# A change to a kernel

A Trainium2 kernel in Tile. Each change is traced through the code before it is run; then its result is given, and at the end why.

## The inputs

The reference program's inputs, by name, type and shape:

~~~text
x: float32 [16, 512, 512]
ctx_768: float32 [16, 120, 384]
g_xattn: float32 [1]
g_ffn: float32 [1]
L0_xattn_Wq: float32 [512, 512]
L0_xattn_bq: float32 [512]
L0_xattn_Wk: float32 [384, 512]
L0_xattn_bk: float32 [512]
L0_xattn_Wv: float32 [384, 512]
L0_xattn_bv: float32 [512]
L0_xattn_Wo: float32 [512, 512]
L0_xattn_bo: float32 [512]
L0_ffn_weight_q: int8 [512, 512]
L0_ffn_weight_scale: float32 [512]
L0_ffn_bias: float32 [512]
~~~

## The kernel

This version passes the check below.

~~~python
from contextlib import ExitStack
import concourse.bass as bass
import concourse.tile as tile
from concourse import mybir, bass_isa
from concourse.masks import make_identity
from concourse._compat import with_exitstack
FP = mybir.dt.float32
HP = mybir.dt.float16
I8 = mybir.dt.int8
I32 = mybir.dt.int32
AF = mybir.ActivationFunctionType
ALU = mybir.AluOpType
AX = mybir.AxisListType
PSUM = bass.MemoryType.PSUM
B, S, D, DC, KV = 16, 512, 512, 384, 120
NS = S // 128
NJ = 4
NG = 4
CQ = D // 128
CK = DC // 128
MAGIC = 12582912.0
MSH = 2.0 ** -15
EXPMASK = 0x7F800000
@with_exitstack
def flamingo(ctx, tc, x, y, g_x, g_f, Wq, bq, Wk, bk, Wv, bv, Wo, bo, w8, wsc, fb, out):
    nc = tc.nc
    act, dve, pool, pe, sp = nc.scalar, nc.vector, nc.gpsimd, nc.tensor, nc.sync
    cp = ctx.enter_context(tc.tile_pool(name="const", bufs=1))
    xp = ctx.enter_context(tc.tile_pool(name="xp", bufs=4))
    fp = ctx.enter_context(tc.tile_pool(name="fp", bufs=2))
    ffp = ctx.enter_context(tc.tile_pool(name="ffp", bufs=4))
    hp = ctx.enter_context(tc.tile_pool(name="hp", bufs=1))
    qsp = ctx.enter_context(tc.tile_pool(name="qsp", bufs=6))
    pp = ctx.enter_context(tc.tile_pool(name="pp", bufs=4))
    op = ctx.enter_context(tc.tile_pool(name="op", bufs=4))
    sm = ctx.enter_context(tc.tile_pool(name="sm", bufs=3))
    ps_s = ctx.enter_context(tc.tile_pool(name="ps_s", bufs=1, space=PSUM))
    ps_o = ctx.enter_context(tc.tile_pool(name="ps_o", bufs=1, space=PSUM))
    ps_g = ctx.enter_context(tc.tile_pool(name="ps_g", bufs=4, space=PSUM))
    x_v = x.rearrange("b (p s) d -> b p s d", s=NS)
    o_v = out.rearrange("b (p s) d -> b p s d", s=NS)
    xt = {}
    def load_x(b):
        xt[b] = xp.tile([128, NS, D], FP, tag="x", name=f"x{b}")
        sp.dma_start(out=xt[b], in_=x_v[b])
    load_x(0)
    wf_q = [pp.tile([128, 2, D], FP, tag="P", name=f"wfq{i}") for i in range(2)]
    for i in range(2):
        act.dma_start(out=wf_q[i], in_=Wq[256 * i : 256 * i + 256, :].rearrange("(c p) n -> p c n", p=128))
    bias3 = cp.tile([128, 3, NJ], FP)
    for i, v in enumerate((bq, bk, bv)):
        act.dma_start(out=bias3[:, i, :], in_=v.rearrange("(j p) -> p j", p=128))
    gates = cp.tile([128, 2], FP)
    act.dma_start(out=gates[:, 0:1], in_=g_x.partition_broadcast(128))
    act.dma_start(out=gates[:, 1:2], in_=g_f.partition_broadcast(128))
    tg = cp.tile([128, 2], FP)
    act.activation(tg, gates, AF.Tanh)
    eps = cp.tile([128, 1], FP)
    pool.memset(eps, 1e-5)
    magic = cp.tile([128, 1], FP)
    pool.memset(magic, MAGIC)
    ident = cp.tile([128, 128], HP)
    make_identity(nc, ident)
    sel = cp.tile([KV, NG, 32], FP)
    pool.memset(sel, 0.0)
    for g in range(NG):
        pool.memset(sel[:, g].rearrange("p (a b) -> p a b", b=NG)[:, :, g : g + 1], 1.0)
    ks = [cp.tile([97, NG, NJ, KV], HP, name=f"ks{i}") for i in range(2)]
    kd = [cp.tile([128, NJ, NG, KV], HP, name=f"kd{i}") for i in range(2)]
    yhl = cp.tile([128, 2, DC], HP)
    for i in range(2):
        pool.memset(ks[i][96:97], -(2.0 ** 15))
        pool.memset(kd[i], 0.0)
    pool.memset(yhl, 0.0)
    stat = cp.tile([128, 8], FP)
    sall = cp.tile([128, 8], FP)
    part = cp.tile([128, 8], FP)
    def amax(dst, src, ax):
        dve.tensor_reduce(dst, src, ax, ALU.max, apply_absolute_value=True)
    for i in range(2):
        amax(part[:, i : i + 1], wf_q[i], AX.XY)
    dve.tensor_tensor(stat[:, 0:1], part[:, 0:1], part[:, 1:2], ALU.max)
    amax(stat[:, 1:2], bias3[:, 0, :], AX.X)
    pool.partition_all_reduce(sall[:, 0:2], stat[:, 0:2], 128, bass_isa.ReduceOp.max)
    def pow2(dst, src):
        dve.tensor_scalar(dst, src, 1e-12, None, ALU.max)
        dve.tensor_single_scalar(dst.bitcast(I32), dst.bitcast(I32), EXPMASK, ALU.bitwise_and)
    tq = cp.tile([128, 1], FP)
    dve.scalar_tensor_tensor(tq, sall[:, 1:2], 1.0 / 512, sall[:, 0:1], ALU.mult, ALU.add)
    p_q = cp.tile([128, 1], FP)
    pow2(p_q, tq)
    s_q = cp.tile([128, 1], FP)
    dve.reciprocal(s_q, p_q)
    dve.tensor_scalar(s_q, s_q, 8.0, None, ALU.mult)
    bq4 = cp.tile([128, NJ], FP)
    dve.tensor_scalar(bq4, bias3[:, 0, :], s_q, 4.0, ALU.mult, ALU.mult)
    w_q = cp.tile([128, 2, CQ, D], HP)
    w_k = cp.tile([128, 2, CK, D], HP)
    w_v = cp.tile([128, 2, CK, D], HP)
    w_o = cp.tile([128, 2, CQ, D], HP)
    def split(wt, c0, n, src, s):
        act.activation(wt[:, 0, c0 : c0 + n, :], src, AF.Copy, scale=s)
        dve.scalar_tensor_tensor(
            wt[:, 1, c0 : c0 + n, :], src, s, wt[:, 0, c0 : c0 + n, :], ALU.mult, ALU.subtract
        )
    for i in range(2):
        split(w_q, 2 * i, 2, wf_q[i], s_q)
    y_f = y.rearrange("b k d -> (b k d)").rearrange("(p f) -> p f", p=128)
    NYF = B * KV * DC // 128
    yp = cp.tile([128, 6], FP)
    for i in range(6):
        yt = qsp.tile([128, NYF // 6], FP, tag="qs", name=f"ys{i}")
        sp.dma_start(out=yt, in_=y_f[:, i * (NYF // 6) : (i + 1) * (NYF // 6)])
        amax(yp[:, i : i + 1], yt, AX.X)
    amax(stat[:, 7:8], yp, AX.X)
    def load_k(w, nm):
        ts = [pp.tile([128, 2, D], FP, tag="P", name=f"wf{nm}{i}") for i in range(2)]
        act.dma_start(out=ts[0], in_=w[0:256, :].rearrange("(c p) n -> p c n", p=128))
        act.dma_start(out=ts[1][:, 0:1, :], in_=w[256:384, :].rearrange("(c p) n -> p c n", p=128))
        return ts
    wf_k = load_k(Wk, "k")
    wf_v = load_k(Wv, "v")
    for i, ts in ((2, wf_k), (4, wf_v)):
        amax(part[:, i : i + 1], ts[0], AX.XY)
        amax(part[:, i + 1 : i + 2], ts[1][:, 0, :], AX.X)
        dve.tensor_tensor(stat[:, i : i + 1], part[:, i : i + 1], part[:, i + 1 : i + 2], ALU.max)
    amax(stat[:, 3:4], bias3[:, 1, :], AX.X)
    amax(stat[:, 5:6], bias3[:, 2, :], AX.X)
    wf_o = [hp.tile([128, 2, D], FP, tag=t, name=f"wfo{i}") for i, t in enumerate(("oh", "ol"))]
    for j in range(NJ):
        for i in range(2):
            act.dma_start(
                out=wf_o[i][32 * j : 32 * j + 32],
                in_=Wo[128 * j + 64 * i : 128 * j + 64 * i + 64, :].rearrange("(g d) n -> d g n", d=32),
            )
    for i in range(2):
        amax(part[:, i : i + 1], wf_o[i], AX.XY)
    dve.tensor_tensor(stat[:, 6:7], part[:, 0:1], part[:, 1:2], ALU.max)
    pool.partition_all_reduce(sall[:, 2:8], stat[:, 2:8], 128, bass_isa.ReduceOp.max)
    pv = cp.tile([128, 6], FP)
    dve.tensor_scalar(pv[:, 0:1], sall[:, 2:3], 1e-12, None, ALU.max)
    dve.tensor_scalar(pv[:, 1:2], sall[:, 4:5], 1e-12, None, ALU.max)
    dve.tensor_scalar(pv[:, 2:4], sall[:, 6:8], 1e-12, None, ALU.max)
    ay = cp.tile([128, 1], FP)
    dve.tensor_scalar(ay, sall[:, 7:8], float(DC), None, ALU.mult)
    dve.scalar_tensor_tensor(pv[:, 4:5], sall[:, 2:3], ay, sall[:, 3:4], ALU.mult, ALU.add)
    dve.scalar_tensor_tensor(pv[:, 5:6], sall[:, 4:5], ay, sall[:, 5:6], ALU.mult, ALU.add)
    pow2(pv, pv)
    iv = cp.tile([128, 6], FP)
    dve.reciprocal(iv, pv)
    s8 = cp.tile([128, 4], FP)
    dve.tensor_scalar(s8, iv[:, 0:4], 8.0, None, ALU.mult)
    s_y = s8[:, 3:4]
    py64 = cp.tile([128, 1], FP)
    dve.tensor_scalar(py64, pv[:, 3:4], 1.0 / 64, None, ALU.mult)
    s_k = cp.tile([128, 1], FP)
    dve.tensor_scalar(s_k, iv[:, 4:5], 2.0 ** 9, None, ALU.mult)
    c_k = cp.tile([128, 1], FP)
    dve.scalar_tensor_tensor(c_k, pv[:, 0:1], py64, s_k, ALU.mult, ALU.mult)
    c_v = cp.tile([128, 1], FP)
    dve.tensor_tensor(c_v, pv[:, 1:2], py64, ALU.mult)
    bks = cp.tile([128, NJ], FP)
    dve.tensor_scalar(bks, bias3[:, 1, :], s_k, None, ALU.mult)
    s_o = cp.tile([128, 1], FP)
    dve.tensor_scalar(s_o, iv[:, 5:6], 2.0 ** 13, None, ALU.mult)
    c_o = cp.tile([128, 1], FP)
    dve.scalar_tensor_tensor(c_o, pv[:, 5:6], 2.0 ** -16, pv[:, 2:3], ALU.mult, ALU.mult)
    dve.tensor_tensor(c_o, c_o, tg[:, 0:1], ALU.mult)
    e_s = cp.tile([128, 1], FP)
    dve.scalar_tensor_tensor(e_s, pv[:, 4:5], (32.0 ** -0.5) / (32.0 * 512.0), p_q, ALU.mult, ALU.mult)
    split(w_k, 0, 2, wf_k[0], s8[:, 0:1])
    split(w_k, 2, 1, wf_k[1][:, 0:1, :], s8[:, 0:1])
    split(w_v, 0, 2, wf_v[0], s8[:, 1:2])
    split(w_v, 2, 1, wf_v[1][:, 0:1, :], s8[:, 1:2])
    for i in range(2):
        split(w_o, 2 * i, 2, wf_o[i], s8[:, 2:3])
    bvb = cp.tile([KV, D], FP)
    act.dma_start(out=bvb, in_=bv.partition_broadcast(KV))
    bob = cp.tile([128, D], FP)
    act.dma_start(out=bob, in_=bo.partition_broadcast(128))
    wsg = cp.tile([128, D], FP)
    act.dma_start(out=wsg, in_=wsc.partition_broadcast(128))
    fbb = cp.tile([128, D], FP)
    act.dma_start(out=fbb, in_=fb.partition_broadcast(128))
    dve.tensor_scalar(bob, bob, tg[:, 0:1], None, ALU.mult)
    dve.tensor_scalar(wsg, wsg, tg[:, 1:2], None, ALU.mult)
    dve.tensor_scalar(fbb, fbb, tg[:, 1:2], None, ALU.mult)
    w8t = pp.tile([128, CQ * D // 4], I32, tag="P", name="w8t")
    act.dma_start(out=w8t.rearrange("p (c n) -> p c n", c=CQ), in_=w8.rearrange("(c p) n -> p c n", p=128))
    w8h = pp.tile([128, CQ * D], HP, tag="P", name="w8h")
    pool.tensor_copy(w8h, w8t.bitcast(I8))
    w_f = cp.tile([128, CQ * CQ, 128], HP)
    sp.dma_start_transpose(w_f, w8h)
    w_fv = w_f.rearrange("p (o i) n -> p i o n", i=CQ)
    def rstd_of(mv, tagp):
        ve = sm.tile([128, NS], FP, tag=tagp + "ve")
        pool.tensor_scalar(ve, mv[:, :, 1], 1e-5, None, ALU.add)
        lg = sm.tile([128, NS], FP, tag=tagp + "lg")
        act.activation(lg, mv[:, :, 1], AF.Ln, bias=eps)
        r0 = sm.tile([128, NS], FP, tag=tagp + "r0")
        act.activation(r0, lg, AF.Exp, scale=-0.5)
        t = sm.tile([128, NS], FP, tag=tagp + "t")
        pool.tensor_tensor(t, r0, r0, ALU.mult)
        pool.tensor_tensor(t, t, ve, ALU.mult)
        pool.tensor_scalar(t, t, -0.5, 1.5, ALU.mult, ALU.add)
        return r0, t
    xT = {}
    def stage_A(b):
        st = sm.tile([128, NS, 6], FP, tag="st1", name="st1")
        mv = sm.tile([128, NS, 2], FP, tag="mv1", name="mv1")
        r4 = sm.tile([128, NS], FP, tag="r4", name="r4")
        box = {}
        items = []
        def stats(s):
            def f():
                dve.bn_stats(st[:, s, :], xt[b][:, s, :])
                dve.bn_aggr(mv[:, s, :], st[:, s, :])
            return f
        def scal():
            for k in ("xh", "xl"):
                box[k] = hp.tile([128, NS, D], HP, tag=k, name=k)
            r0, t = rstd_of(mv, "a")
            dve.scalar_tensor_tensor(r4, r0, 4.0, t, ALU.mult, ALU.mult)
        def norm(s):
            def f():
                xf = ffp.tile([128, D], FP, tag="f", name="xf")
                dve.tensor_scalar(
                    xf, xt[b][:, s, :], mv[:, s, 0:1], r4[:, s : s + 1], ALU.subtract, ALU.mult
                )
                xh, xl = box["xh"], box["xl"]
                act.activation(xh[:, s, :], xf, AF.Copy)
                pool.tensor_tensor(xl[:, s, :], xf, xh[:, s, :], ALU.subtract)
                pool.tensor_tensor(xt[b][:, s, :], xt[b][:, s, :], bob, ALU.add)
            return f
        def tr():
            t = [hp.tile([128, NS * CQ, 128], HP, tag=f"xT{i}", name=f"xT{i}") for i in range(2)]
            sp.dma_start_transpose(t[0], box["xh"].rearrange("p s d -> p (s d)"))
            sp.dma_start_transpose(t[1], box["xl"].rearrange("p s d -> p (s d)"))
            xT[b] = [v.rearrange("d (s c) p -> d c s p", c=CQ) for v in t]
        for s in range(NS):
            items.append((b - 1.55 + 0.05 * s, stats(s)))
        items.append((b - 1.36, scal))
        for s in range(NS):
            items.append((b - 1.34 + 0.08 * s, norm(s)))
        items.append((b - 1.0, tr))
        return items
    V = {}
    kst = {}
    def stage_K(b):
        i = b % 2
        def ld():
            yt = hp.tile([KV, DC], FP, tag="y", name="yt")
            sp.dma_start(out=yt, in_=y[b])
            kst["y", b] = yt
        def sp_():
            yt = kst["y", b]
            act.activation(yhl[0:KV, 0, :], yt, AF.Copy, scale=s_y[0:KV])
            dve.scalar_tensor_tensor(
                yhl[0:KV, 1, :], yt, s_y[0:KV], yhl[0:KV, 0, :], ALU.mult, ALU.subtract
            )
            yT = hp.tile([128, 2, CK, 128], HP, tag="yT", name="yT")
            sp.dma_start_transpose(
                yT.rearrange("d h c p -> d (h c) p"), yhl.rearrange("p h d -> p (h d)")
            )
            kst["yT", b] = yT
        def kproj():
            yT = kst["yT", b]
            pk = ps_g.tile([128, NJ, KV], FP, tag="g", name="pk")
            for j in range(NJ):
                n = 0
                for c in range(CK):
                    for (wi, yi) in ((0, 0), (0, 1), (1, 0)):
                        pe.matmul(
                            pk[:, j, :], w_k[:, wi, c, 128 * j : 128 * j + 128], yT[:, yi, c, 0:KV],
                            start=n == 0, stop=n == 3 * CK - 1,
                        )
                        n += 1
            kf = hp.tile([128, NJ, KV], FP, tag="kf", name="kf")
            dve.scalar_tensor_tensor(
                kf, pk, c_k, bks.unsqueeze(2).to_broadcast([128, NJ, KV]), ALU.mult, ALU.add
            )
            kh = hp.tile([128, NJ, KV], HP, tag="kh", name="kh")
            act.activation(kh, kf, AF.Copy)
            kl = hp.tile([128, NJ, KV], HP, tag="kl", name="kl")
            pool.tensor_tensor(kl, kf, kh, ALU.subtract)
            for g in range(NG):
                r = slice(32 * g, 32 * g + 32)
                sp.dma_start(out=kd[i][r, :, g, :], in_=kh[r])
                sp.dma_start(out=ks[i][0:32, g], in_=kh[r])
                sp.dma_start(out=ks[i][32:64, g], in_=kh[r])
                sp.dma_start(out=ks[i][64:96, g], in_=kl[r])
        def vproj():
            yT = kst["yT", b]
            pvv = ps_g.tile([KV, D], FP, tag="g", name="pvv")
            n = 0
            for c in range(CK):
                for (yi, wi) in ((0, 0), (0, 1), (1, 0)):
                    pe.matmul(
                        pvv, yT[:, yi, c, 0:KV], w_v[:, wi, c, :], start=n == 0, stop=n == 3 * CK - 1
                    )
                    n += 1
            V[b] = fp.tile([KV, D], FP, tag="V", name="V")
            dve.scalar_tensor_tensor(V[b], pvv, c_v[0:KV], bvb, ALU.mult, ALU.add)
        return [(b - 2.0, ld), (b - 1.5, sp_), (b - 1.05, kproj), (b - 0.3, vproj)]
    QS = {}
    qhl = {}
    def stage_Q(b):
        items = []
        qh = fp.tile([128, NJ, S], HP, tag="qh", name="qh")
        ql = hp.tile([128, NJ, S], HP, tag="xl", name="ql")
        qhl[b] = qh
        def proj(j):
            def f():
                pq = ps_g.tile([128, S], FP, tag="g", name="pq")
                n = 0
                for c in range(CQ):
                    for (wi, xi) in ((0, 0), (0, 1), (1, 0)):
                        pe.matmul(
                            pq.rearrange("p (s t) -> p s t", t=128),
                            w_q[:, wi, c, 128 * j : 128 * j + 128], xT[b][xi][:, c],
                            start=n == 0, stop=n == 3 * CQ - 1,
                        )
                        n += 1
                act.activation(qh[:, j, :], pq, AF.Identity, bias=bq4[:, j : j + 1])
                dve.scalar_tensor_tensor(
                    ql[:, j, :], pq, bq4[:, j : j + 1], qh[:, j, :], ALU.add, ALU.subtract
                )
            return f
        def stack():
            for g in range(NG):
                t = qsp.tile([97, NJ, S], HP, tag="qs", name=f"qs{b}_{g}")
                QS[b, g] = t
                r = slice(32 * g, 32 * g + 32)
                sp.dma_start(out=t[0:32], in_=qh[r])
                sp.dma_start(out=t[32:64], in_=ql[r])
                sp.dma_start(out=t[64:96], in_=qh[r])
        for j in range(NJ):
            items.append((b - 0.9 + 0.14 * j, proj(j)))
        items.append((b - 0.45, stack))
        return items
    def stage_C(b):
        i = b % 2
        items = []
        M = sm.tile([128, NS, NG, NJ], FP, tag="M", name="M")
        def mx(j, s):
            def f():
                pm = ps_g.tile([128, NG, KV], FP, tag="g", name="pm")
                pe.matmul(
                    pm, qhl[b][:, j, 128 * s : 128 * s + 128], kd[i][:, j], start=True, stop=True
                )
                dve.tensor_reduce(M[:, s, :, j], pm, AX.X, ALU.max)
            return f
        def row():
            Mh = sm.tile([128, NS, NG * NJ], HP, tag="Mh", name="Mh")
            dve.tensor_scalar(Mh, M.rearrange("p s g j -> p s (g j)"), MSH, None, ALU.mult)
            pmt = ps_g.tile([16, S], FP, tag="g", name="pmt")
            for s in range(NS):
                pe.matmul(pmt[:, 128 * s : 128 * s + 128], Mh[:, s, :], ident, start=True, stop=True)
            mT = hp.tile([16, S], HP, tag="mT", name="mT")
            act.activation(mT, pmt, AF.Copy)
            for g in range(NG):
                sp.dma_start(out=QS[b, g][96:97], in_=mT[4 * g : 4 * g + 4, :])
        for j in range(NJ):
            for s in range(NS):
                items.append((b - 0.7 + 0.14 * j + 0.03 * s, mx(j, s)))
        items.append((b - 0.1, row))
        return items
    den = {}
    Ou = {}
    OT = {}
    def stage_D(b):
        i = b % 2
        items = []
        P = {}
        def sc(g, h):
            def f():
                pss = ps_s.tile([KV, 2, S], FP, tag="s", name="pss")
                for k in range(2):
                    j = 2 * h + k
                    pe.matmul(pss[:, k, :], ks[i][:, g, j, :], QS[b, g][:, j, :], start=True, stop=True)
                P[g, h] = pp.tile([KV, 2, S], FP, tag="P", name="P")
                act.activation(P[g, h], pss, AF.Exp, scale=e_s[0:KV])
            return f
        def av(g):
            def f():
                if g == 0:
                    den[b] = ps_o.tile([128, S], FP, tag="den", name="den")
                po = ps_o.tile([128, S], FP, tag="o", name="po")
                for j in range(NJ):
                    r = slice(32 * j, 32 * j + 32)
                    pe.matmul(po[r], V[b][:, 128 * j + 32 * g : 128 * j + 32 * g + 32],
                              P[g, j // 2][:, j % 2, :], start=True, stop=True,
                              tile_position=(0, 32 * j))
                for j in range(NJ):
                    r = slice(32 * j, 32 * j + 32)
                    pe.matmul(den[b][r], sel[:, g, :], P[g, j // 2][:, j % 2, :],
                              start=g == 0, stop=g == NG - 1, tile_position=(0, 32 * j))
                Ou[b, g] = op.tile([128, S], FP, tag="ou", name="ou")
                act.activation(Ou[b, g], po, AF.Copy, scale=s_o)
            return f
        def rec():
            rc = hp.tile([128, S], FP, tag="rc", name="rc")
            dve.reciprocal(rc, den[b])
            Ou[b, "rc"] = rc
            OT[b] = [hp.tile([128, NG, S], HP, tag=t, name=t) for t in ("oh", "ol")]
        def fin(g):
            def f():
                R = ffp.tile([128, D], FP, tag="f", name="R")
                dve.stream_shuffle(R, Ou[b, "rc"], [g] * 32)
                o = Ou[b, g]
                pool.tensor_tensor(o, o, R, ALU.mult)
                act.activation(OT[b][0][:, g, :], o, AF.Copy)
                pool.tensor_tensor(OT[b][1][:, g, :], o, OT[b][0][:, g, :], ALU.subtract)
            return f
        for g in range(NG):
            for h in range(2):
                items.append((b + 0.24 * g + 0.12 * h, sc(g, h)))
            items.append((b + 0.24 * g + 0.25, av(g)))
        items.append((b + 1.0, rec))
        for g in range(NG):
            items.append((b + 1.02 + 0.04 * g, fin(g)))
        return items
    def stage_W(b):
        items = []
        st = sm.tile([128, NS, 6], FP, tag="st2", name="st2")
        mv = sm.tile([128, NS, 2], FP, tag="mv2", name="mv2")
        am = sm.tile([128, NS], FP, tag="am", name="am")
        nm = sm.tile([128, NS], FP, tag="nm", name="nm")
        xs = sm.tile([128, NS], FP, tag="xs", name="xs")
        qs = sm.tile([128, NS], FP, tag="qsc", name="qsc")
        xc = hp.tile([128, NS, D], FP, tag="xc", name="xc")
        box = {}
        def wo(s):
            def f():
                pw = ps_g.tile([128, D], FP, tag="g", name="pw")
                n = 0
                for g in range(NG):
                    for (oi, wi) in ((0, 0), (0, 1), (1, 0)):
                        pe.matmul(pw, OT[b][oi][:, g, 128 * s : 128 * s + 128], w_o[:, wi, g, :],
                                  start=n == 0, stop=n == 3 * NG - 1)
                        n += 1
                x1 = xt[b][:, s, :]
                dve.scalar_tensor_tensor(x1, pw, c_o, x1, ALU.mult, ALU.add)
                dve.bn_stats(st[:, s, :], x1)
                dve.bn_aggr(mv[:, s, :], st[:, s, :])
                pool.tensor_scalar(nm[:, s : s + 1], mv[:, s, 0:1], -1.0, None, ALU.mult)
                act.activation(xc[:, s, :], x1, AF.Identity, bias=nm[:, s : s + 1])
                amax(am[:, s : s + 1], xc[:, s, :], AX.X)
                pool.tensor_tensor(x1, x1, fbb, ALU.add)
            return f
        def scal():
            box["q"] = hp.tile([128, NS, D], HP, tag="xT0", name="xq")
            r0, t = rstd_of(mv, "w")
            r = sm.tile([128, NS], FP, tag="r2", name="r2")
            pool.tensor_tensor(r, r0, t, ALU.mult)
            a = sm.tile([128, NS], FP, tag="a2", name="a2")
            pool.tensor_tensor(a, am, r, ALU.mult)
            dve.tensor_scalar(a, a, 1e-6, None, ALU.max)
            pool.tensor_scalar(xs, a, 1.0 / 127.0, None, ALU.mult)
            ra = sm.tile([128, NS], FP, tag="ra", name="ra")
            dve.reciprocal(ra, a)
            dve.scalar_tensor_tensor(qs, ra, 127.0, r, ALU.mult, ALU.mult)
        def quant(s):
            def f():
                act.activation(xc[:, s, :], xc[:, s, :], AF.Identity, bias=magic, scale=qs[:, s : s + 1])
                dve.tensor_scalar(box["q"][:, s, :], xc[:, s, :], MAGIC, None, ALU.subtract)
            return f
        def tr():
            box["T"] = hp.tile([128, NS * CQ, 128], HP, tag="xqT", name="xqT")
            sp.dma_start_transpose(box["T"], box["q"].rearrange("p s d -> p (s d)"))
        def ffn(s):
            def f():
                pf = ps_g.tile([128, D], FP, tag="g", name="pf")
                for c in range(CQ):
                    pe.matmul(pf.rearrange("p (o n) -> p o n", n=128), box["T"][:, s * CQ + c, :],
                              w_fv[:, c], start=c == 0, stop=c == CQ - 1)
                t = ffp.tile([128, D], FP, tag="f", name="t")
                dve.scalar_tensor_tensor(t, pf, xs[:, s : s + 1], wsg, ALU.mult, ALU.mult)
                pool.tensor_tensor(xt[b][:, s, :], xt[b][:, s, :], t, ALU.add)
            return f
        def store():
            sp.dma_start(out=o_v[b], in_=xt[b])
        for s in range(NS):
            items.append((b + 1.22 + 0.1 * s, wo(s)))
        items.append((b + 1.61, scal))
        for s in range(NS):
            items.append((b + 1.63 + 0.05 * s, quant(s)))
        items.append((b + 1.85, tr))
        for s in range(NS):
            items.append((b + 1.98 + 0.08 * s, ffn(s)))
        items.append((b + 2.3, store))
        return items
    todo = []
    for b in range(B):
        if b:
            todo.append((b - 2.2, lambda b=b: load_x(b)))
        todo += [(b - 1.56, "A", b), (b - 2.01, "K", b), (b - 0.91, "Q", b), (b - 0.71, "C", b),
                 (b - 0.001, "D", b), (b + 1.21, "W", b)]
    import heapq
    stages = {"A": stage_A, "K": stage_K, "Q": stage_Q, "C": stage_C, "D": stage_D, "W": stage_W}
    h = []
    n = 0
    for it in todo:
        h.append((round(it[0], 5), n, it[1:]))
        n += 1
    heapq.heapify(h)
    while h:
        _, _, it = heapq.heappop(h)
        if callable(it[0]):
            it[0]()
        else:
            for k, f in stages[it[0]](it[1]):
                heapq.heappush(h, (round(k, 5), n, (f,)))
                n += 1
_INS = [
    "x", "ctx_768", "g_xattn", "g_ffn", "L0_xattn_Wq", "L0_xattn_bq", "L0_xattn_Wk", "L0_xattn_bk",
    "L0_xattn_Wv", "L0_xattn_bv", "L0_xattn_Wo", "L0_xattn_bo", "L0_ffn_weight_q",
    "L0_ffn_weight_scale", "L0_ffn_bias",
]
def build(nc, args):
    with tile.TileContext(nc, schedule_with_timeline_sim=True) as tc:
        flamingo(tc, *args)
def kernel(**inputs):
    import numpy as _np
    import concourse.bacc as _bacc
    from concourse.bass_utils import run_bass_kernel_spmd as _run
    nc = _bacc.Bacc("TRN2", target_bir_lowering=False, num_devices=1)
    arrays, args = {}, []
    for name in _INS:
        a = _np.ascontiguousarray(inputs[name])
        if a.dtype.itemsize == 1:
            a = a.view(_np.int32)
        arrays[f"in_{name}_dram"] = a
        args.append(
            nc.dram_tensor(f"in_{name}_dram", a.shape, mybir.dt.from_np(a.dtype), kind="ExternalInput").ap()
        )
    args.append(nc.dram_tensor("out_0_dram", (B, S, D), FP, kind="ExternalOutput").ap())
    build(nc, args)
    r = _run(nc, [arrays], core_ids=[0])
    return r.results[0]["out_0_dram"]
~~~

## The check

Each version is built for the chip and then run in the instruction-level simulator with its race detector on. The run must end, and the outputs must be finite and agree with the reference within bounds. A version can fail by a data race, a semaphore race, a deadlock, NaN or inf, wrong values, a read of memory that it has not written, or a refusal by the build. The simulator fills memory that was never written with NaN and refuses most reads of bytes that still belong to an earlier tile. Tile gives a tile its slot at its first write; tiles of one tag take their slots in the order in which the code first writes them, while other ready work may be reordered; a deadlock over slots is found when the kernel is built.

## Change 1, to the kernel above

~~~diff
--- before.py
+++ after.py
@@ -55,8 +55,8 @@
     act.dma_start(out=gates[:, 1:2], in_=g_f.partition_broadcast(128))
     tg = cp.tile([128, 2], FP)
     act.activation(tg, gates, AF.Tanh)
-    eps = cp.tile([128, 1], FP)
-    pool.memset(eps, 1e-5)
+    mhalf = cp.tile([128, NS], FP)
+    pool.memset(mhalf, -0.5)
     magic = cp.tile([128, 1], FP)
     pool.memset(magic, MAGIC)
     ident = cp.tile([128, 128], HP)
@@ -195,10 +195,8 @@
     def rstd_of(mv, tagp):
         ve = sm.tile([128, NS], FP, tag=tagp + "ve")
         pool.tensor_scalar(ve, mv[:, :, 1], 1e-5, None, ALU.add)
-        lg = sm.tile([128, NS], FP, tag=tagp + "lg")
-        act.activation(lg, mv[:, :, 1], AF.Ln, bias=eps)
         r0 = sm.tile([128, NS], FP, tag=tagp + "r0")
-        act.activation(r0, lg, AF.Exp, scale=-0.5)
+        pool.tensor_tensor(r0, ve, mhalf, ALU.pow)
         t = sm.tile([128, NS], FP, tag=tagp + "t")
         pool.tensor_tensor(t, r0, r0, ALU.mult)
         pool.tensor_tensor(t, t, ve, ALU.mult)
@@ -493,7 +491,7 @@
     todo = []
     for b in range(B):
         if b:
-            todo.append((b - 2.2, lambda b=b: load_x(b)))
+            todo.append((b - 1.69, lambda b=b: load_x(b)))
         todo += [(b - 1.56, "A", b), (b - 2.01, "K", b), (b - 0.91, "Q", b), (b - 0.71, "C", b),
                  (b - 0.001, "D", b), (b + 1.21, "W", b)]
     import heapq
@@ -518,7 +516,7 @@
     "L0_ffn_weight_scale", "L0_ffn_bias",
 ]
 def build(nc, args):
-    with tile.TileContext(nc, schedule_with_timeline_sim=True) as tc:
+    with tile.TileContext(nc) as tc, tc.manual_schedule():
         flamingo(tc, *args)
 def kernel(**inputs):
     import numpy as _np
~~~

### Trace

1. The diff, in order.
 - Const `eps` [128,1] becomes `mhalf` [128,NS], a Pool memset of -0.5.
 - `rstd_of` loses `lg` and the Ln and Exp activations; `r0` now comes from `pool.tensor_tensor(r0, ve, mhalf, ALU.pow)`.
 - `load_x(b)` moves from key b-2.2 to b-1.69 (tag `x`, 4 slots).
 - `build` drops the timeline-sim scheduler and enters `tc.manual_schedule()`, so the emitted order matters on every queue.

2. Is `mhalf` complete and the pow legal? The memset precedes every stage and fills [128,4]. `ve`, `r0` and `mhalf` are all [128,4] fp32 in SBUF, and the Trainium skill forbids Pool only PSUM. `ve` = variance + 1e-5 is positive, so the result is finite. The Trainium skill does not list pow for this engine.

3. Do the numbers hold? r0 = ve^-0.5, and t = 1.5 - 0.5·r0²·ve is close to 1. `r4` = 4·r0·t, the same value as before. No reader of `eps` or `lg` remains. With Ln gone, ACT no longer computes the root, while Exp stays in `sc`.
 Several Pool instructions now follow one another on the same partitions. The Pool hazard in the skill concerns partitions written by a different core; here every lane reads its own partition, and Tile tracks the dependency.

4. Tag `x`, 4 slots: x0..x3 take slots 0..3. x4 reuses x0's slot. Its load key is 4-1.69 = 2.31 and `store` of x0 is 2.3, so the store is emitted first on SP. For b=15 the load is 13.31 and the store of x11 is 13.3. The old key 1.8 would have put the load ahead of the store on one queue. First use, `stats` at b-1.55, follows the load at b-1.69. Closed.

5. The other rings in emitted order.
 - `xl`: xl(b) b-1.34 to b-1.0, ql(b) b-0.9 to b-0.45, xl(b+1) from b-0.34.
 - `xT0`: xT(b) b-1.0 to b-0.48; xq(b-2) b-0.37 to b-0.15; xT(b+1) at b.
 - `P`, 4 slots: the fifth tile is at b+0.48, after `av(0)` at b+0.25.
 - `qs`, 6 slots: stack(b+1) at b+0.55 reuses QS[b,0] and QS[b,1], last read at b+0.36.
 - `ou`: fin(3) at b+1.14 precedes av(0) of b+1 at b+1.25.
 - `den`: rec at b+1.0 precedes b+1.25.
 - `xc` ends b+1.78, next b+2.22; `xqT` ends b+2.22, next b+2.85; `oh` and `ol` end b+1.52, next b+2.02.
 - Setup `P`: wfv reuses wfq after `split(w_q...)`; w8t and w8h follow the splits of wf_k.
 Each of these closes.

6. `yT`, one slot: written in `sp_` at b-1.5, read by `kproj` at b-1.05 and `vproj` at b-0.3. The next write is `sp_` of b+1 at b-0.5, before `vproj(b)`. For b=0: yT(1) is emitted at -0.5 and vproj(0) at -0.3. Does SP, stopped at that transpose, hold something vproj(0) needs?

7. Behind it on SP is `stack(0)` at -0.45. Pool's first xl write of `norm(0)` for b=1, at -0.34, needs ql(0) released and so waits on that stack. PE up to -0.3 holds proj(3) at -0.48 and mx matmuls; these need xT(0), kd and `qh`, all issued on SP or computed earlier. DVE must drain the pm banks: its `xf` write at -0.34 has a free `f` slot and needs r4 from Pool work at -0.36, ahead of Pool's stall. ACT writes xh, free since tr(0) at -1.0. So vproj(0) is reached and yT is released; SP then proceeds.

8. A middle trip, b=8: PE also carries sc(7) at 7.48 and 7.6, whose QS[7] rows were sent at 6.9; W(6) needs scal at 7.61, Pool work ahead of the stall at 7.66, and quant's xT0 slot is freed by proj(3) at 7.52. None waits on SP work behind 7.5. The last inversion, yT(15) at 13.5, is the same. With per-engine order no cycle exists. A builder demanding one global order for slots would stop here; the printed lines do not settle which.

9. Banks: `s` 2, `den` 1, `o` 1, `g` 4, total 8, unchanged. SBUF shrinks by `lg`.

10. Forecast: arithmetic and the x ring close. The riskiest access is the early yT(b+1) write, closed by vproj(b) depending on nothing behind it on SP. The residual risk is a slot deadlock at build; a pass is somewhat likelier.

Verdict before the run: it passes the check (chance of passing: 57 in 100).

### Result

The version passed the check.

## Why change 1 passed

A near version deadlocked:

~~~text
DeadlockException: Deadlock detected!
Tile x4_1387 (needed by I-1388, InstDMACopy from kernel.py::45) is waiting for a slot of tag 'x' of pool 'xp' (bufs=4); all of that tag's slots are held by x0_93, x1_309, x2_560, x3_896.
If the tiles on a line above must be live at the same time, raise bufs= for their tag or give some of them another tag.
  line 538, in kernel: build(nc, args)
  line 521, in build: with tile.TileContext(nc) as tc, tc.manual_schedule():
~~~

From that version to this one:

~~~diff
--- before.py
+++ after.py
@@ -56,6 +56,6 @@
     tg = cp.tile([128, 2], FP)
     act.activation(tg, gates, AF.Tanh)
-    eps = cp.tile([128, 1], FP)
-    pool.memset(eps, 1e-5)
+    mhalf = cp.tile([128, NS], FP)
+    pool.memset(mhalf, -0.5)
     magic = cp.tile([128, 1], FP)
     pool.memset(magic, MAGIC)
@@ -196,8 +196,6 @@
         ve = sm.tile([128, NS], FP, tag=tagp + "ve")
         pool.tensor_scalar(ve, mv[:, :, 1], 1e-5, None, ALU.add)
-        lg = sm.tile([128, NS], FP, tag=tagp + "lg")
-        act.activation(lg, mv[:, :, 1], AF.Ln, bias=eps)
         r0 = sm.tile([128, NS], FP, tag=tagp + "r0")
-        act.activation(r0, lg, AF.Exp, scale=-0.5)
+        pool.tensor_tensor(r0, ve, mhalf, ALU.pow)
         t = sm.tile([128, NS], FP, tag=tagp + "t")
         pool.tensor_tensor(t, r0, r0, ALU.mult)
@@ -494,5 +492,5 @@
     for b in range(B):
         if b:
-            todo.append((b - 2.2, lambda b=b: load_x(b)))
+            todo.append((b - 1.69, lambda b=b: load_x(b)))
         todo += [(b - 1.56, "A", b), (b - 2.01, "K", b), (b - 0.91, "Q", b), (b - 0.71, "C", b),
                  (b - 0.001, "D", b), (b + 1.21, "W", b)]
~~~

The `x` ring could most easily have broken. `xp` has `bufs=4`, so x4 must take x0's slot, and the last access to x0 is `store`, `sp.dma_start(out=o_v[b], in_=xt[b])`, at key 0 + 2.3. Under `tc.manual_schedule()` the emitted order stands on each queue, and both the load and the store are SP DMAs.

`todo.append((b - 1.69, lambda b=b: load_x(b)))` puts x4 at 2.31, behind that store. The same gap of 0.01 holds through x15 at 13.31 and the store of x11 at 13.3. The load still precedes its first reader, `stats`, at b-1.55.

The near version kept `b - 2.2`, so x4 came at 1.8, ahead of the store at 2.3 that would free its slot. Its message names that: x4 waits for tag 'x' while x0, x1, x2 and x3 hold all four slots. Its traceback shows `manual_schedule()` already there. In the original kernel the same key passed without manual scheduling, where other ready work, the store of x0 included, could be reordered ahead of the load.

The deciding rule comes from the code's keys and the message: a slot-taking instruction must not stand on its own queue ahead of the access that frees the slot.

The `pow` rewrite touches no `x` slot and also passed.

The trace in hindsight. The forecast was right. Step 4 decided it: 2.31 against 2.3, 13.31 against 13.3, and the old key at 1.8 ahead of the store, which is the near version's failure.

The result settles step 8's doubt about a global order: `sp_` of b+1 at b-0.5 is emitted before `vproj(b)` at b-0.3, and the build accepted it, which agrees with step 7's argument that `vproj(b)` runs on another engine and needs nothing behind that write on SP. It also settles for the build and simulator, not for a chip, step 2's open point about pow on Pool. Step 10 ranked `yT` above the `x` ring, though the ring's margin is only 0.01 in key.

To carry over. When a Tile kernel goes over to manual scheduling, compute for each tag the emitted place of the access that frees a slot and of the write that reuses it. If both stand on one queue, as this load and store do on SP, the freeing access must come first.
